# A change to a kernel

A Trainium2 kernel in raw Bass. Each change is traced through the code before it is run; then its result is given, and at the end why.

## The inputs

From the reference program:

~~~python
kernel_name = 'mk_decoder_postln_d1_seqx_r4_33bc7c'
~~~

The reference program's inputs, by name, type and shape:

~~~text
x: float32 [16, 256, 256]
ctx_2048: float32 [16, 77, 512]
L0_attn_Wqkv: float32 [256, 768]
L0_attn_Wproj: float32 [256, 256]
L0_attn_bproj: float32 [256]
L0_xattn_w_qkv: float32 [768, 256]
L0_xattn_w_proj: float32 [256, 256]
L0_xattn_b_proj: float32 [256]
L0_ffn_router_w: float32 [8, 256]
L0_ffn_router_b: float32 [8]
L0_ffn_gate_w: float32 [8, 1024, 256]
L0_ffn_up_w: float32 [8, 1024, 256]
L0_ffn_down_w: float32 [8, 256, 1024]
~~~

## The kernel

This version passes the check below. Parts that the changes do not touch are left out, as marked.

~~~python
import concourse.bass as bass
from concourse import mybir
from contextlib import ExitStack
B, N, C, H, D = 16, 256, 256, 16, 16
NCTX = 77
BAND = 8
P = 128
TT = N // P
KT = C // P
WIN = P + BAND
W0 = [0, N - WIN]
NK = N + NCTX
EPS = 1e-5
SCALE = float(D) ** -0.5
NE, F = 8, 1024
FM = F // P
TM = 384
# ... lines 18 to 20 left out
SPARE = NE * CAP
NSPARE = NTILE - 2 * B * N // TM
NSLOT = SPARE + NSPARE * TM
LEVELS = (B * N + TM - 1) // TM
# ... lines 25 to 33 stand in the diff
    def __init__(self, s, par, half, low, high):
        self.s, self.par, self.half, self.low, self.high = s, par, half, low, high
    def since(self, n):
        return self.low >= n
    def before(self, n):
        return self.high < n
def steps(eng, body, total=B, front=4, back=2, chain=None, per_pair=0):
    for s in range(front):
        body(Step(s, s % 2, s // 2, s, s))
    pairs = (total - front - back) // 2
    start = chain.at if chain else 0
    with eng.Fori(0, pairs) as i:
        if chain:
            chain.at, chain.inside = i * per_pair + start, 0
        for par in range(2):
            body(Step(i * 2 + (front + par), par, i + front // 2, front + par, total - back - 2 + par))
        if chain:
            assert chain.inside == per_pair, chain.inside
    if chain:
        chain.at, chain.inside = start + pairs * per_pair, None
    for s in range(total - back, total):
        body(Step(s, s % 2, s // 2, s, s))
def alone(eng):
    eng.nop(nofuse=True)
class Chain:
    def __init__(self, eng, sem):
        self.eng, self.sem, self.at, self.inside = eng, sem, 0, None
    def link(self, ins, apart=False):
        self.at = self.at + 1
        if self.inside is not None:
            self.inside += 1
        ins.then_inc(self.sem, 1)
# ... lines 66 to 72 stand in the diff
    with ctx:
        def sb(name, shape, dt=fp32):
            return ctx.enter_context(nc.sbuf_tensor(name, shape, dt))
        def sem(name):
# ... lines 77 to 99 stand in the diff
        def _(sp):
            sp.dma_start(w[:], hbm["wqkv"].rearrange("(k p) n -> p k n", p=P)).then_inc(weights_loaded, 16)
# ... lines 102 to 120 stand in the diff
                        for k in range(KT):
                            last = nc.tensor.matmul(ps[st.par][b][:, m * N:(m + 1) * N],
                                                    w[:, k, b * C + m * P:b * C + (m + 1) * P],
                                                    xT[:, st.par, k], start=(k == 0), stop=(k == KT - 1))
                    last.then_inc(filled, 1)
                for t in range(TT):
                    for k in range(KT):
                        last = nc.tensor.matmul(ps[st.par][2][:, t * C:(t + 1) * C],
                                                xT[:, st.par, k, t * P:(t + 1) * P], w[:, k, 2 * C:],
                                                start=(k == 0), stop=(k == KT - 1))
                last.then_inc(v_filled, 1)
# ... lines 132 to 196 stand in the diff
    u = "c_" if cross else "b_"
    keys = NK if cross else N
    qd, kd, vd = (hbm[n + ("2" if cross else "1")] for n in "qkv")
# ... lines 200 to 203 left out
    chunks = 3 if cross else 2
    ctx = ExitStack()
    with ctx:
        def sb(name, shape, dt=fp32):
            return ctx.enter_context(nc.sbuf_tensor(u + name, shape, dt))
        def sem(name):
# ... lines 210 to 218 stand in the diff
        nm = sb("nm", [P, 2, H, TT])
# ... lines 220 to 248 stand in the diff
            idxf = sb("idxf", [P, TT, 2])
            hot = sb("hot", [P, TT * 2, NE])
# ... lines 251 to 256 left out
            pick = sb("pick", [P, TT * 2, NE])
            slotf = sb("slotf", [P, TT * 2])
# ... lines 259 to 265 stand in the diff
        st_bank = [bank(f"st{i}") for i in range(2)]
        tl_bank = bank("tl")
# ... lines 268 to 282 stand in the diff
        tr_filled, tr_drained = sem("tr_filled"), sem("tr_drained")
        dve_seq, act_seq, pool_seq = sem("dve_seq"), sem("act_seq"), sem("pool_seq")
# ... lines 285 to 291 left out
        else:
            q_filled, k_filled, v_filled = sem("q_filled"), sem("k_filled"), sem("v_filled")
            high_ready, res_ready = sem("high_ready"), sem("res_ready")
            v_drained, planes_ready = sem("v_drained"), sem("planes_ready")
            p_stored = sem("p_stored")
        block = ctx.enter_context(nc.Block())
        def tail(body, st):
            if st.since(1):
# ... lines 300 to 324 stand in the diff
                sp.dma_start(resid[:, par], x_in[bass.ds(s, 1)].rearrange("a (t p) n -> p (a t) n", p=P)
                             ).then_inc(rest_loaded[par], 16)
# ... lines 327 to 343 stand in the diff
                             ).then_inc(x_stored[st.par], 16)
            def store_projected(st):
                sp.wait_ge(planes_ready, st.s * 2 + 2)
                for b, name in ((0, "q2"), (1, "k2")):
                    sp.dma_start(hbm[name][bass.ds(st.s, 1), :, :, 0:N].rearrange(
                        "a l (m p) t -> p (a l) m t", p=P), planes[:, b].rearrange(
                        "p l (m t) -> p l m t", m=KT)).then_inc(p_stored, 16)
                sp.wait_ge(v_drained, st.s + 1)
                alone(sp)
# ... lines 353 to 369 stand in the diff
                    sp.wait_ge(pv_filled, st.s * UNITS + UNITS)
                    alone(sp)
# ... lines 372 to 380 left out
            for par in range(2):
# ... lines 382 to 401 stand in the diff
                        for t in range(TT):
                            last = nc.tensor.matmul(
                                out[:, t * WIN:(t + 1) * WIN], qs[0:ROWS, st.par, h, t * P:(t + 1) * P],
# ... lines 405 to 407 left out
            def scores(st, pair):
                if pair == 0:
                    pe.wait_ge(nm_loaded[st.par], st.half * 48 + 48)
                for e in range(2):
                    h = pair * 2 + e
                    if st.since(1) or h >= 2:
                        pe.wait_ge(st_drained, st.s * H + (h - 1))
# ... lines 415 to 427 left out
                    last.then_inc(st_filled, 1)
# ... lines 429 to 436 left out
            def weigh(st, g):
                if g == 0:
                    pe.wait_ge(rest_loaded[st.par], (st.half + 1) * (3 if cross else 2) * 16)
                pe.wait_ge(st_drained, st.s * H + (g + 1) * HU)
                if cross:
                    pe.wait_ge(tl_drained, st.s * (H // 2) + (g + 1) * (HU // 2))
                if st.since(1) or g >= 1:
                    pe.wait_ge(pv_drained, st.s * UNITS + g)
# ... lines 445 to 456 left out
                last.then_inc(pv_filled, 1)
            def turn_maxima(st):
                pe.wait_ge(nmp_ready, st.s + 1)
                if st.since(2):
                    pe.wait_ge(rk_drained if cross else res_ready, st.s - 1 if cross else st.s * 2 - 2)
                alone(pe)
                out = m1[0:3 * H, 0:N // 2].bitcast(bf16)
                for t in range(TT):
                    last = nc.tensor.transpose(out[:, t * P:(t + 1) * P],
# ... lines 466 to 472 stand in the diff
                    for g in range(UNITS):
                        last = nc.tensor.matmul(m0[:, t * C:(t + 1) * C], on[:, g, t * P:(t + 1) * P], wp[:, g],
                                                start=(g == 0), stop=(g == UNITS - 1))
                last.then_inc(op_filled, 1)
            def turn_x(st):
                pe.wait_ge(xn_ready, st.s + 1)
                if st.before(B - 1):
                    pe.wait_ge(nm_drained, st.s + 2)
                else:
                    pe.wait_ge(nm_drained, B)
# ... lines 483 to 487 left out
            def project_next(st):
                pe.wait_ge(tr_drained, st.s + 1)
                pe.wait_ge(op_drained, st.s + 1)
                for b, out, filled in ((0, m0, q_filled), (1, m1, k_filled)):
# ... lines 492 to 496 left out
                    last.then_inc(filled, 1)
                pe.wait_ge(res_ready, st.s * 2 + 1)
# ... lines 499 to 519 left out
            first = Step(0, 0, 0, 0, 0)
# ... lines 521 to 551 left out
        @block.scalar
# ... lines 553 to 559 stand in the diff
                    act.wait_ge(pv_filled, st.s * UNITS + (g - 1))
                for e in range(2):
                    h = pair * 2 + e
                    act.wait_ge(st_filled, st.s * H + (h + 1))
                    nc.scalar.activation(pm[:, g % 2, h % HU], st_bank[e][:, 0:wide], ACT.Exp,
                                         scale=SCALE).then_inc(st_drained, 1)
                if cross:
                    act.wait_ge(tl_filled, st.s * (H // 2) + (pair + 1))
                    nc.scalar.activation(pt[:, g % 2, pair % 2 * 2:pair % 2 * 2 + 2], tl_bank[0:NCTX].rearrange(
                        "p (e t) -> p e t", e=2), ACT.Exp, scale=SCALE).then_inc(tl_drained, 1)
            def drain_maxima(st):
                act.wait_ge(nm_filled, st.s + 1)
# ... lines 572 to 577 stand in the diff
                    act.wait_ge(lg_filled if cross else v_filled, st.s)
                nc.scalar.copy(xnT[:].rearrange("p k t -> p (k t)"), m1[:]).then_inc(tr_drained, 1)
# ... lines 580 to 589 stand in the diff
            def gates(st):
# ... lines 591 to 596 left out
            drain_maxima(Step(0, 0, 0, 0, 0))
            def step(st):
# ... lines 599 to 607 left out
                if st.before(B - 1):
                    drain_maxima(Step(st.s + 1, 1 - st.par, st.half + st.par, st.low + 1, st.high + 1))
# ... lines 610 to 615 left out
            else:
                high(last)
# ... lines 618 to 637 stand in the diff
                    dve.wait_ge(nmp_ready, st.s - 1)
                for n in range(first, first + share[part]):
                    dve.wait_ge(sm_filled, st.s * tiles + (n + 1))
                    if cross:
                        h, t = n // TT, n % TT
                        nc.vector.reduce_max(nm[:, st.par, h, t:t + 1], sm_bank[n % 2][:, 0:NK], AX.X,
                                             negate=True).then_inc(sm_drained, 1)
# ... lines 645 to 659 stand in the diff
                nc.vector.tensor_tensor(y[:, st.par].rearrange("p t n -> p (t n)"), m0[:],
# ... lines 661 to 669 left out
            def norm(st):
# ... lines 671 to 676 left out
                if st.since(2):
                    dve.wait_ge(x_stored[st.par], st.half * 16)
                    dve.wait_ge(tr_filled, st.s - 1)
                    if cross:
                        dve.wait_ge(scattered[st.par], st.half * 64)
# ... lines 682 to 685 left out
            def residue(st):
                for b, out in ((0, m0), (1, m1)):
# ... lines 688 to 694 stand in the diff
                nc.vector.tensor_tensor(logit[:].rearrange("p t e -> p (t e)"), m0[:, 0:TT * NE],
                                        rb[:].rearrange("p t e -> p (t e)"), ALU.add).then_inc(lg_drained, 1)
# ... lines 697 to 704 left out
                nc.vector.tensor_tensor(gap[:], top[:, :, 1], top[:, :, 0], ALU.subtract).then_inc(gap_ready, 1)
# ... lines 706 to 737 left out
            first = Step(0, 0, 0, 0, 0)
# ... lines 739 to 761 left out
            else:
                residue(last)
# ... lines 764 to 770 stand in the diff
                    pool.wait_ge(nm_filled, st.s - 1)
                alone(pool)
# ... lines 773 to 776 left out
                nc.gpsimd.tensor_tensor(nmp[:, st.par, :, 2], nmr[:, st.par], nmp[:, st.par, :, 1],
                                        ALU.subtract).then_inc(nmp_ready, 1)
            def low(st):
                for b in range(2):
                    pool.wait_ge(res_ready, st.s * 2 + (b + 1))
# ... lines 782 to 789 stand in the diff
                alone(pool)
# ... lines 791 to 809 left out
def experts(nc, hbm, kept):
    fp32, i32 = mybir.dt.float32, mybir.dt.int32
    ALU, ACT, AX = mybir.AluOpType, mybir.ActivationFunctionType, mybir.AxisListType
    ctx = ExitStack()
    with ctx:
        def sb(name, shape, dt=fp32):
            return ctx.enter_context(nc.sbuf_tensor("e_" + name, shape, dt))
        def sem(name):
            return ctx.enter_context(nc.semaphore("e_" + name))
        def bank(name):
            return ctx.enter_context(nc.psum_tensor("e_" + name, [P, 512], fp32))
        const = sb("const", [P, NCONST])
# ... lines 822 to 846 left out
        const_loaded, map_ready, padded = sem("const_loaded"), sem("map_ready"), sem("padded")
# ... lines 848 to 855 left out
        block = ctx.enter_context(nc.Block())
# ... lines 857 to 859 left out
        def _(sp):
# ... lines 861 to 863 left out
            for e in range(NE):
                row = sp.value_load(tail_of[0:1, e:e + 1], min_val=0, max_val=SPARE - TM)
# ... lines 866 to 869 left out
            def row(st):
                return sp.value_load(row_of[0:1, bass.ds(st.s, 1)], min_val=0, max_val=NSLOT - TM)
            def store(st):
                sp.wait_ge(y_ready, st.s + 1)
                alone(sp)
                sp.dma_start(slots("ys", st.s * TM), y[:, st.par]).then_inc(y_stored[st.par], 16)
# ... lines 876 to 967 left out
            chain.link(nc.vector.tensor_tensor(tailf[:], kept["count"][0:1], table(REGION, NE)[0:1], ALU.add))
# ... lines 969 to 992 left out
def combine(nc, hbm, kept):
    fp32, u32 = mybir.dt.float32, mybir.dt.uint32
    ALU, ACT = mybir.AluOpType, mybir.ActivationFunctionType
    ctx = ExitStack()
    with ctx:
        def sb(name, shape, dt=fp32):
            return ctx.enter_context(nc.sbuf_tensor("o_" + name, shape, dt))
        def sem(name):
            return ctx.enter_context(nc.semaphore("o_" + name))
# ... lines 1002 to 1016 left out
        eps = sb("eps", [P, 1])
        eps_set, region_loaded = sem("eps_set"), sem("region_loaded")
        x_loaded = [sem(f"x_loaded{i}") for i in range(2)]
# ... lines 1020 to 1022 left out
        stored = [sem(f"stored{i}") for i in range(2)]
        dve_seq, act_seq = sem("dve_seq"), sem("act_seq")
        block = ctx.enter_context(nc.Block())
# ... lines 1026 to 1028 left out
        def _(sp):
            sp.dma_start(region[:], hbm["const"][:, REGION:REGION + NE]).then_inc(region_loaded, 16)
            def step(st):
# ... lines 1032 to 1034 left out
                if st.since(2):
                    before = Step(st.s - 2, st.par, st.half - 1, st.low - 2, st.high - 2)
# ... lines 1037 to 1069 left out
        def _(dve):
# ... lines 1071 to 1111 left out
            def norm(st):
# ... lines 1113 to 1118 left out
                if st.since(2):
                    dve.wait_ge(stored[st.par], st.half * 16)
# ... lines 1121 to 1133 left out
def program(nc, hbm):
    fp32, bf16 = mybir.dt.float32, mybir.dt.bfloat16
    def scratch(name, shape, dt=fp32):
        hbm[name] = nc.dram_tensor("scratch_" + name, shape, dt, kind="Internal").ap()
# ... lines 1138 to 1143 left out
    scratch("x1", [B, N, C])
    scratch("x2", [B, N, C])
# ... lines 1146 to 1158 stand in the diff
        combine(nc, hbm, kept)
def constants():
# ... lines 1161 to 1165 left out
    for t in range(TT):
        apart = np.abs(t * P + p - (W0[t] + np.arange(WIN)))
# ... lines 1168 to 1174 left out
def kernel(x, ctx_2048, L0_attn_Wqkv, L0_attn_Wproj, L0_attn_bproj, L0_xattn_w_qkv, L0_xattn_w_proj,
           L0_xattn_b_proj, L0_ffn_router_w, L0_ffn_router_b, L0_ffn_gate_w, L0_ffn_up_w, L0_ffn_down_w):
    import numpy as np
    import concourse.bacc as bacc
# ... lines 1179 to 1184 stand in the diff
    def down(a):
        a = np.asarray(a).reshape(NE, C, FM, P)
# ... lines 1187 to 1196 stand in the diff
        "const": constants(),
    }
    nc = bacc.Bacc("TRN2", target_bir_lowering=False, num_devices=1)
    hbm = {n: nc.dram_tensor("in_" + n, a.shape, mybir.dt.from_np(a.dtype), kind="ExternalInput").ap()
           for n, a in arrays.items()}
    hbm["out"] = nc.dram_tensor("out_x", [B, N, C], mybir.dt.float32, kind="ExternalOutput").ap()
# ... lines 1203 to 1205 left out
~~~

## The check

Each version is built for the chip and then run in the instruction-level simulator with its race detector on. The run must end, and the outputs must be finite and agree with the reference within bounds. A version can fail by a data race, a semaphore race, a deadlock, NaN or inf, wrong values, a read of memory that it has not written, or a refusal by the build. The simulator fills memory that was never written with NaN and refuses most reads of bytes that still belong to an earlier tile. The race detector takes semaphore waits and drains, with what follows from them, as order. Queue order serves between TensorE's matmuls and transposes, except in the row-tile case below; on another engine it does not order a compute instruction's write after an earlier compute instruction's read, whatever the distance. It also counts as data races, when nothing orders them, two engines on one PSUM bank and 32-partition quadrant, reads included; two matmuls from different row tiles of one tiling mode into one bank and quadrant; and two Pool instructions in which different Q7 cores both read or both write the same 16 partitions, the cores being counted from each operand's start partition. A wait on an engine's compute instruction covers its earlier compute instructions. Most reads of SBUF or PSUM bytes last written under another tensor's name are refused, padding included.

## Change 1, to the kernel above

~~~diff
--- before.py
+++ after.py
@@ -25,9 +25,9 @@
 NTOK = B * N // P
 UNITS, HU = 4, 4
 MASKED = -1e30
-QSPLIT = [0, 0, 0, 1, 1, 2]
-KSPLIT = [0, 1, 2, 0, 1, 0]
-ROWS = len(QSPLIT) * D
+PLANES = {"q": [(0, 3), (0, 2), (0, 1)], "k": [(0, 3), (1, 3), (2, 3)]}
+ROWS = 6 * D
+HALVES = 2
 SIZES = [P, P, TT * WIN, NE, NE * LEVELS, NE * NE, NTILE * NE, NE]
 IDENT, UPPER, MASK, EXPERT, LEVEL, LOWER, TILE, REGION, NCONST = [sum(SIZES[:i]) for i in range(9)]
 class Step:
@@ -66,7 +66,9 @@
         self.eng.wait_ge(self.sem, self.at)
         if apart:
             alone(self.eng)
-def project_first(nc, hbm):
+def kept_at(b, plane):
+    return 2 - plane if b else plane
+def project_first(nc, hbm, kept):
     fp32, bf16 = mybir.dt.float32, mybir.dt.bfloat16
     ALU = mybir.AluOpType
     ctx = ExitStack()
@@ -77,23 +79,20 @@
             return ctx.enter_context(nc.semaphore(name))
         w = sb("a_w", [P, KT, 3 * C])
         xT = sb("a_xT", [P, 2, KT, N])
-        cT = sb("a_cT", [P, 2, KT, NCTX])
+        cT = sb("a_cT", [P, 2, KT * NCTX])
         res = sb("a_res", [P, 2, 2, KT * N])
         planes = sb("a_planes", [P, 2, 2, 3, KT * N], bf16)
         cres = sb("a_cres", [P, 2, KT * NCTX])
         cplanes = sb("a_cplanes", [P, 2, 3, KT * NCTX], bf16)
-        va = sb("a_va", [P, 2, TT, H, 2 * D])
+        vo = sb("a_vo", [P, 2, TT, H, 2 * D])
         ps = [[ctx.enter_context(nc.psum_tensor(f"a_ps{a}{b}", [P, 512], fp32)) for b in range(3)]
               for a in range(2)]
-        weights_loaded = sem("a_weights_loaded")
+        weights_loaded, kept_loaded, zeroed = sem("a_weights_loaded"), sem("a_kept_loaded"), sem("a_zeroed")
         x_loaded = [sem(f"a_x_loaded{i}") for i in range(2)]
         ones_set = sem("a_ones_set")
         q_filled, k_filled, v_filled = sem("a_q_filled"), sem("a_k_filled"), sem("a_v_filled")
-        high_ready = sem("a_high_ready")
-        v_ready = sem("a_v_ready")
-        res_ready = sem("a_res_ready")
-        planes_ready = sem("a_planes_ready")
-        pool_seq = sem("a_pool_seq")
+        high_ready, res_ready, mid_ready = sem("a_high_ready"), sem("a_res_ready"), sem("a_mid_ready")
+        v_ready, low_ready = sem("a_v_ready"), sem("a_low_ready")
         stored = [sem(f"a_stored{i}") for i in range(2)]
         block = ctx.enter_context(nc.Block())
         @block.sync
@@ -102,19 +101,42 @@
             def load(st):
                 if st.since(2):
                     sp.wait_ge(v_filled, st.s - 1)
-                    sp.wait_ge(planes_ready, st.s * 2 - 2)
+                    sp.wait_ge(low_ready, st.s * 3 - 3)
+                    alone(sp)
                 sp.dma_start(xT[:, st.par], hbm["xT"][bass.ds(st.s, 1)].rearrange("a (k p) t -> p (a k) t", p=P)
                              ).then_inc(x_loaded[st.par], 16)
-                sp.dma_start(cT[:, st.par], hbm["ctxT"][bass.ds(st.s, 1), 0:C].rearrange(
-                    "a (k p) t -> p (a k) t", p=P)).then_inc(x_loaded[st.par], 16)
+                sp.dma_start(cT[:, st.par].rearrange("p (k t) -> p k t", k=KT),
+                             hbm["ckT"][bass.ds(st.s, 1)].rearrange("a (k p) t -> p (a k) t", p=P)
+                             ).then_inc(x_loaded[st.par], 16)
+                if st.since(2):
+                    store(Step(st.s - 2, st.par, st.half - 1, st.low - 2, st.high - 2))
+            def store(st):
+                for b, name in ((0, "q1"), (1, "k1")):
+                    sp.wait_ge(low_ready, st.s * 3 + (b + 2))
+                    alone(sp)
+                    sp.dma_start(hbm[name][bass.ds(st.s, 1)].rearrange("a l (m p) t -> p (a l) m t", p=P),
+                                 planes[:, st.par, b].rearrange("p l (m t) -> p l m t", m=KT)
+                                 ).then_inc(stored[st.par], 16)
+                sp.dma_start(hbm["k2"][bass.ds(st.s, 1), :, :, N:].rearrange("a l (m p) t -> p (a l) m t", p=P),
+                             cplanes[:, st.par].rearrange("p l (m t) -> p l m t", m=KT)
+                             ).then_inc(stored[st.par], 16)
+                sp.wait_ge(v_ready, st.s + 1)
+                alone(sp)
+                sp.dma_start(hbm["v1"][bass.ds(st.s, 1)].rearrange("a (t p) n -> p (a t) n", p=P),
+                             vo[:, st.par].rearrange("p t h d -> p t (h d)")).then_inc(stored[st.par], 16)
             steps(sp, load)
+            for s in range(B - 2, B):
+                store(Step(s, s % 2, s // 2, s, s))
+            for par in range(2):
+                sp.wait_ge(stored[par], 64 * B // 2)
+            sp.wait_ge(kept_loaded, 16 * kept["loads"])
         @block.tensor
         def _(pe):
             pe.wait_ge(weights_loaded, 16)
             def project(st):
                 pe.wait_ge(x_loaded[st.par], st.half * 32 + 32)
                 if st.since(2):
-                    pe.wait_ge(res_ready, st.s * 2 - 2)
+                    pe.wait_ge(res_ready, st.s * 3 - 3)
                     pe.wait_ge(v_ready, st.s - 1)
                 for b, filled in ((0, q_filled), (1, k_filled)):
                     for m in range(KT):
@@ -132,65 +154,72 @@
             steps(pe, project)
         @block.scalar
         def _(act):
+            for j in range(HU):
+                for name in ("wp1", "wp2"):
+                    if j == 0:
+                        act.wait_ge(zeroed, 1 if name == "wp1" else 2)
+                    act.dma_start(kept[name][32 * j:32 * j + D], hbm[name].rearrange(
+                        "(a j d) n -> j d a n", j=HU, d=D)[j]).then_inc(kept_loaded, 16)
+            act.dma_start(kept["wp1"][D:D + 1, 0], hbm["bp1"]).then_inc(kept_loaded, 16)
+            act.dma_start(kept["wp2"][D:D + 1, 0], hbm["bp2"]).then_inc(kept_loaded, 16)
+            act.dma_start(kept["wx"][:], hbm["wx"].rearrange("(k p) n -> p k n", p=P)).then_inc(kept_loaded, 16)
+            act.dma_start(kept["const"][:], hbm["const"]).then_inc(kept_loaded, 16)
+            act.dma_start(kept["rw"][:], hbm["rw"].rearrange("(k p) e -> p k e", p=P)).then_inc(kept_loaded, 16)
+            for t in range(TT):
+                act.dma_start(kept["rb"][:, t], hbm["rb"].to_broadcast([P, NE])).then_inc(kept_loaded, 16)
             act.wait_ge(ones_set, 1)
-            def high(st):
+            def split(st):
                 if st.since(2):
                     act.wait_ge(stored[st.par], st.half * 64)
-                act.wait_ge(q_filled, st.s + 1)
-                nc.scalar.copy(planes[:, st.par, 0, 0], ps[st.par][0][:]).then_inc(high_ready, 1)
-                act.wait_ge(k_filled, st.s + 1)
-                nc.scalar.copy(planes[:, st.par, 1, 0], ps[st.par][1][:]).then_inc(high_ready, 1)
+                act.wait_ge(x_loaded[st.par], st.half * 32 + 32)
+                nc.scalar.copy(cplanes[:, st.par, kept_at(1, 0)], cT[:, st.par]).then_inc(high_ready, 1)
+                for b, filled in ((0, q_filled), (1, k_filled)):
+                    act.wait_ge(filled, st.s + 1)
+                    nc.scalar.copy(planes[:, st.par, b, kept_at(b, 0)], ps[st.par][b][:]).then_inc(high_ready, 1)
+                act.wait_ge(res_ready, st.s * 3 + 1)
+                nc.scalar.copy(cplanes[:, st.par, kept_at(1, 1)], cres[:, st.par]).then_inc(mid_ready, 1)
+                for b in range(2):
+                    act.wait_ge(res_ready, st.s * 3 + (b + 2))
+                    nc.scalar.copy(planes[:, st.par, b, kept_at(b, 1)], res[:, st.par, b]).then_inc(mid_ready, 1)
                 act.wait_ge(v_filled, st.s + 1)
-                nc.scalar.copy(va[:, st.par, :, :, 0:D],
+                nc.scalar.copy(vo[:, st.par, :, :, 0:D],
                                ps[st.par][2][:].rearrange("p (t h d) -> p t h d", t=TT, h=H)).then_inc(v_ready, 1)
-            steps(act, high)
+            steps(act, split)
         @block.vector
         def _(dve):
-            nc.vector.memset(va[:, :, :, :, D:], 1.0).then_inc(ones_set, 1)
-            def residue(st):
+            nc.vector.memset(vo[:, :, :, :, D:], 1.0).then_inc(ones_set, 1)
+            def split(st):
+                dve.wait_ge(high_ready, st.s * 3 + 1)
+                nc.vector.tensor_tensor(cres[:, st.par], cT[:, st.par], cplanes[:, st.par, kept_at(1, 0)],
+                                        ALU.subtract).then_inc(res_ready, 1)
                 for b in range(2):
-                    dve.wait_ge(high_ready, st.s * 2 + (b + 1))
-                    if st.since(2):
-                        dve.wait_ge(planes_ready, st.s * 2 - 2)
-                    nc.vector.tensor_tensor(res[:, st.par, b], ps[st.par][b][:], planes[:, st.par, b, 0],
-                                            ALU.subtract).then_inc(res_ready, 1)
-            steps(dve, residue)
+                    dve.wait_ge(high_ready, st.s * 3 + (b + 2))
+                    nc.vector.tensor_tensor(res[:, st.par, b], ps[st.par][b][:],
+                                            planes[:, st.par, b, kept_at(b, 0)], ALU.subtract).then_inc(res_ready, 1)
+                dve.wait_ge(mid_ready, st.s * 3 + 1)
+                nc.vector.tensor_tensor(cplanes[:, st.par, kept_at(1, 2)], cres[:, st.par],
+                                        cplanes[:, st.par, kept_at(1, 1)], ALU.subtract).then_inc(low_ready, 1)
+                for b in range(2):
+                    dve.wait_ge(mid_ready, st.s * 3 + (b + 2))
+                    nc.vector.tensor_tensor(planes[:, st.par, b, kept_at(b, 2)], res[:, st.par, b],
+                                            planes[:, st.par, b, kept_at(b, 1)], ALU.subtract).then_inc(low_ready, 1)
+            steps(dve, split)
+            dve.wait_ge(kept_loaded, 16 * kept["loads"])
+            const = kept["const"]
+            nc.vector.tensor_copy(kept["identb"][:], const[:, IDENT:IDENT + P])
+            nc.vector.tensor_copy(kept["trib"][:], const[:, UPPER:UPPER + P])
+            nc.vector.tensor_copy(kept["maskb"][:].rearrange("p t n -> p (t n)"), const[:, MASK:MASK + TT * WIN])
+            for i in range(2 * TT):
+                nc.vector.tensor_copy(kept["iota4"][:, i], const[:, EXPERT:EXPERT + NE])
         @block.gpsimd
         def _(pool):
-            chain = Chain(pool, pool_seq)
-            def low(st):
-                pool.wait_ge(x_loaded[st.par], st.half * 32 + 32)
-                if st.since(2):
-                    pool.wait_ge(stored[st.par], st.half * 64)
-                alone(pool)
-                c = cT[:, st.par].rearrange("p k t -> p (k t)")
-                chain.link(nc.gpsimd.tensor_copy(cplanes[:, st.par, 0], c))
-                chain.link(nc.gpsimd.tensor_tensor(cres[:, st.par], c, cplanes[:, st.par, 0], ALU.subtract),
-                           apart=True)
-                chain.link(nc.gpsimd.tensor_copy(cplanes[:, st.par, 1], cres[:, st.par]))
-                nc.gpsimd.tensor_tensor(cplanes[:, st.par, 2], cres[:, st.par], cplanes[:, st.par, 1],
-                                        ALU.subtract).then_inc(planes_ready, 1)
-                for b in range(2):
-                    pool.wait_ge(res_ready, st.s * 2 + (b + 1))
-                    alone(pool)
-                    chain.link(nc.gpsimd.tensor_copy(planes[:, st.par, b, 1], res[:, st.par, b]))
-                    last = nc.gpsimd.tensor_tensor(planes[:, st.par, b, 2], res[:, st.par, b],
-                                                   planes[:, st.par, b, 1], ALU.subtract)
-                last.then_inc(planes_ready, 1)
-                pool.wait_ge(planes_ready, st.s * 2 + 2)
-                pool.wait_ge(v_ready, st.s + 1)
-                for b, name in ((0, "q1"), (1, "k1")):
-                    pool.dma_start(hbm[name][bass.ds(st.s, 1)].rearrange("a l (m p) t -> p (a l) m t", p=P),
-                                   planes[:, st.par, b].rearrange("p l (m t) -> p l m t", m=KT)
-                                   ).then_inc(stored[st.par], 16)
-                pool.dma_start(hbm["k2"][bass.ds(st.s, 1), :, :, N:].rearrange("a l (m p) t -> p (a l) m t", p=P),
-                               cplanes[:, st.par].rearrange("p l (m t) -> p l m t", m=KT)
-                               ).then_inc(stored[st.par], 16)
-                pool.dma_start(hbm["v1"][bass.ds(st.s, 1)].rearrange("a (t p) n -> p (a t) n", p=P),
-                               va[:, st.par].rearrange("p t h d -> p t (h d)")).then_inc(stored[st.par], 16)
-            steps(pool, low, chain=chain, per_pair=10)
-            for par in range(2):
-                pool.wait_ge(stored[par], 64 * B // 2)
+            nc.gpsimd.memset(kept["wp1"][:], 0.0).then_inc(zeroed, 1)
+            nc.gpsimd.memset(kept["wp2"][:], 0.0).then_inc(zeroed, 1)
+            nc.gpsimd.memset(kept["ks"][ROWS:ROWS + 3], 1.0)
+            nc.gpsimd.memset(kept["va"][:, :, :, :, D:], 1.0)
+            nc.gpsimd.memset(kept["onesb"][:], 1.0)
+            nc.gpsimd.memset(kept["eps"][:], EPS)
+            nc.gpsimd.memset(kept["count"][:], 0.0)
 def attention(nc, hbm, kept, cross):
     fp32, bf16, i32, u32 = mybir.dt.float32, mybir.dt.bfloat16, mybir.dt.int32, mybir.dt.uint32
     ALU, ACT, AX = mybir.AluOpType, mybir.ActivationFunctionType, mybir.AxisListType
@@ -210,9 +239,7 @@
             return ctx.enter_context(nc.semaphore(u + name))
         def bank(name):
             return ctx.enter_context(nc.psum_tensor(u + name, [P, 512], fp32))
-        qs = sb("qs", [ROWS + 3, 2, H, N], bf16)
-        ks = sb("ks", [ROWS + 3, 2, H, keys], bf16)
-        va = sb("va", [P, 2, chunks, H, 2 * D])
+        qs, ks, va = kept["qs"], kept["ks"], kept["va"]
         resid = sb("resid", [P, 2, TT, C])
         pm = sb("pm", [P, 2, HU, wide])
         pt = sb("pt", [NCTX, 2, HU, N]) if cross else None
@@ -220,29 +247,22 @@
         nmr = sb("nmr", [P, 2, TT, H])
         nmp = sb("nmp", [P, 2, TT, 3, H], bf16)
         nmT = sb("nmT", [3 * H, 2, N], bf16)
-        den = sb("den", [P, N])
-        rden = sb("rden", [P, N])
+        turned = sb("turned", [P, 2, N])
+        rden = sb("rden", [P, 2, N // 32, 1])
         on = sb("on", [P, UNITS, N])
-        wp = sb("wp", [P, UNITS, C])
+        wp = kept["wp2" if cross else "wp1"]
         y = sb("y", [P, 2, TT, C])
         stats = sb("stats", [P, TT, 6])
         mv = sb("mv", [P, 2, TT, 2])
         lnv = sb("lnv", [P, 2, TT])
         rstd = sb("rstd", [P, 2, TT])
         newton = sb("newton", [P, 2, TT])
-        eps = sb("eps", [P, 1])
         xn = sb("xn", [P, 2, TT, C])
         xnT = sb("xnT", [P, KT, N])
-        const = sb("const", [P, NCONST])
-        identb = sb("identb", [P, P], bf16)
-        maskb = sb("maskb", [P, TT, WIN], bf16)
+        const, identb, maskb, eps = kept["const"], kept["identb"], kept["maskb"], kept["eps"]
         ident = const[:, IDENT:IDENT + P]
         if cross:
-            rw = sb("rw", [P, KT, NE])
-            rb = sb("rb", [P, TT, NE])
-            trib = sb("trib", [P, P], bf16)
-            onesb = sb("onesb", [P, P], bf16)
-            iota4 = sb("iota4", [P, 2 * TT, NE])
+            rw, rb, trib, onesb, iota4 = (kept[n] for n in ("rw", "rb", "trib", "onesb", "iota4"))
             logit = sb("logit", [P, TT, NE])
             top = sb("top", [P, TT, 8])
             topi = sb("topi", [P, TT, 8], u32)
@@ -259,7 +279,7 @@
             slot = sb("slot", [P, 2, TT * 2], u32)
             base = kept["count"]
         else:
-            w = sb("w", [P, KT, 3 * C])
+            w = kept["wx"]
             res = sb("res", [P, 2, KT * N])
             planes = sb("planes", [P, 2, 3, KT * N], bf16)
             vo = sb("vo", [P, TT, H, 2 * D])
@@ -268,15 +288,14 @@
         sm_bank = [bank(f"sm{i}") for i in range(2)]
         pv_bank = bank("pv")
         m0, m1 = bank("m0"), bank("m1")
-        const_loaded, weights_loaded = sem("const_loaded"), sem("weights_loaded")
-        zeroed, setup_done = sem("zeroed"), sem("setup_done")
-        qk_loaded = [[sem(f"qk_loaded{a}{b}") for b in range(UNITS)] for a in range(2)]
+        ones_set = sem("ones_set")
+        qk_loaded = [[sem(f"qk_loaded{a}{b}") for b in range(HALVES)] for a in range(2)]
         nm_loaded = [sem(f"nm_loaded{i}") for i in range(2)]
         rest_loaded = [sem(f"rest_loaded{i}") for i in range(2)]
         sm_filled, sm_drained = sem("sm_filled"), sem("sm_drained")
         st_filled, st_drained = sem("st_filled"), sem("st_drained")
         tl_filled, tl_drained = sem("tl_filled"), sem("tl_drained")
-        pv_filled, pv_drained = sem("pv_filled"), sem("pv_drained")
+        pv_filled, pv_drained, on_ready = sem("pv_filled"), sem("pv_drained"), sem("on_ready")
         nmp_ready, nm_filled, nm_drained = sem("nmp_ready"), sem("nm_filled"), sem("nm_drained")
         op_filled, op_drained = sem("op_filled"), sem("op_drained")
         stats_ready, rstd_ready, xn_ready = sem("stats_ready"), sem("rstd_ready"), sem("xn_ready")
@@ -300,25 +319,15 @@
                 body(Step(st.s - 1, 1 - st.par, st.half - (1 - st.par), st.low - 1, st.high - 1))
         @block.sync
         def _(sp):
-            sp.dma_start(const[:], hbm["const"]).then_inc(const_loaded, 16)
-            sp.wait_ge(zeroed, 1)
-            for j in range(HU):
-                sp.dma_start(wp[32 * j:32 * j + D], hbm["wp2" if cross else "wp1"].rearrange(
-                    "(a j d) n -> j d a n", j=HU, d=D)[j]).then_inc(weights_loaded, 16)
-            sp.dma_start(wp[D:D + 1, 0], hbm["bp2" if cross else "bp1"]).then_inc(weights_loaded, 16)
-            if cross:
-                sp.dma_start(rw[:], hbm["rw"].rearrange("(k p) e -> p k e", p=P)).then_inc(weights_loaded, 16)
-                for t in range(TT):
-                    sp.dma_start(rb[:, t], hbm["rb"].to_broadcast([P, NE])).then_inc(weights_loaded, 16)
-            else:
-                sp.dma_start(w[:], hbm["wx"].rearrange("(k p) n -> p k n", p=P)).then_inc(weights_loaded, 16)
-            def load_qk(s, par, g):
-                hs = slice(g * HU, g * HU + HU)
-                for split, dst, src in ((QSPLIT, qs, qd), (KSPLIT, ks, kd)):
-                    for r, pl in enumerate(split):
-                        sp.dma_start(dst[r * D:r * D + D, par, hs],
-                                     src[bass.ds(s, 1), pl, g * HU * D:(g + 1) * HU * D].rearrange(
-                                         "a (h d) t -> d (a h) t", h=HU)).then_inc(qk_loaded[par][g], 16)
+            def load_qk(s, par, half):
+                hs = slice(half * H // HALVES, (half + 1) * H // HALVES)
+                for name, dst, src, n in (("q", qs, qd, N), ("k", ks, kd, keys)):
+                    view, row = src.rearrange("s l (d h) t -> s (l d) h t", h=H), 0
+                    for lo, hi in PLANES[name]:
+                        sp.dma_start(dst[row:row + (hi - lo) * D, par, hs, 0:n],
+                                     view[bass.ds(s, 1), lo * D:hi * D, hs].rearrange("a p h t -> p (a h) t")
+                                     ).then_inc(qk_loaded[par][half], 16)
+                        row += (hi - lo) * D
             def load_rest(s, par):
                 sp.dma_start(va[:, par, 0:TT].rearrange("p t h d -> p t (h d)"),
                              vd[bass.ds(s, 1)].rearrange("a (t p) n -> p (a t) n", p=P)).then_inc(rest_loaded[par], 16)
@@ -327,17 +336,10 @@
                 if cross:
                     sp.dma_start(va[0:NCTX, par, TT, :, 0:D], hbm["ctx"][bass.ds(s, 1), :, C:].rearrange(
                         "a p (h d) -> p (a h) d", h=H)).then_inc(rest_loaded[par], 16)
-            def load_nm(st):
-                sp.wait_ge(nm_drained, st.s + 1)
-                for pl in range(3):
-                    sp.dma_start(qs[ROWS + pl:ROWS + pl + 1, st.par], nmT[pl * H:pl * H + H, st.par]
-                                 ).then_inc(nm_loaded[st.par], 16)
-            sp.wait_ge(setup_done, 2)
             for s in range(2):
-                for g in range(UNITS):
-                    load_qk(s, s, g)
+                for half in range(HALVES):
+                    load_qk(s, s, half)
                 load_rest(s, s)
-            load_nm(Step(0, 0, 0, 0, 0))
             def store_x(st):
                 sp.wait_ge(xn_ready, st.s + 1)
                 sp.dma_start(x_out[bass.ds(st.s, 1)].rearrange("a (t p) n -> p (a t) n", p=P), xn[:, st.par]
@@ -353,17 +355,15 @@
                 sp.dma_start(hbm["v2"][bass.ds(st.s, 1)].rearrange("a (t p) n -> p (a t) n", p=P),
                              vo[:].rearrange("p t h d -> p t (h d)")).then_inc(p_stored, 16)
             def step(st):
-                for g in range(UNITS):
+                for half in range(HALVES):
                     if st.before(B - 2):
                         if cross:
-                            sp.wait_ge(tl_filled, st.s * (H // 2) + (g + 1) * (HU // 2))
+                            sp.wait_ge(tl_filled, st.s * (H // 2) + (half + 1) * (H // 2 // HALVES))
                         else:
-                            sp.wait_ge(st_filled, st.s * H + (g + 1) * HU)
-                        load_qk(st.s + 2, st.par, g)
-                    if g == 0:
+                            sp.wait_ge(st_filled, st.s * H + (half + 1) * (H // HALVES))
+                        load_qk(st.s + 2, st.par, half)
+                    if half == 0:
                         tail(store_x, st)
-                if st.before(B - 1):
-                    load_nm(Step(st.s + 1, 1 - st.par, st.half + st.par, st.low + 1, st.high + 1))
                 if not cross:
                     tail(store_projected, st)
                 if st.before(B - 2):
@@ -382,20 +382,18 @@
                 sp.wait_ge(x_stored[par], 16 * B // 2)
         @block.tensor
         def _(pe):
-            pe.wait_ge(weights_loaded, (HU + 1 + (1 + TT if cross else 1)) * 16)
-            pe.wait_ge(setup_done, 3)
             def maxima(st, part):
                 first = sum(share[:part])
                 for n in range(first, first + share[part]):
                     h, t = (n // TT, n % TT) if cross else (n, 0)
-                    if n == first or (h % HU == 0 and t == 0):
-                        pe.wait_ge(qk_loaded[st.par][h // HU], (st.half + 1) * 2 * len(QSPLIT) * 16)
+                    if h % (H // HALVES) == 0 and (n % TT == 0 or not cross):
+                        pe.wait_ge(qk_loaded[st.par][h // (H // HALVES)], (st.half + 1) * 6 * 16)
                     if st.since(1) or n >= 2:
                         pe.wait_ge(sm_drained, st.s * tiles + (n - 1))
                     out = sm_bank[n % 2]
                     if cross:
                         last = nc.tensor.matmul(out[:, 0:NK], qs[0:ROWS, st.par, h, t * P:(t + 1) * P],
-                                                ks[0:ROWS, st.par, h], start=True, stop=True)
+                                                ks[0:ROWS, st.par, h, 0:NK], start=True, stop=True)
                     else:
                         nc.tensor.matmul(out[:, 0:TT * WIN], identb[:], maskb[:], start=True, stop=False,
                                          skip_group_check=True)
@@ -466,7 +464,7 @@
                                                nmp[:, st.par, t].rearrange("p l h -> p (l h)"), identb[:])
                 last.then_inc(nm_filled, 1)
             def project(st):
-                pe.wait_ge(pv_drained, st.s * UNITS + UNITS)
+                pe.wait_ge(on_ready, st.s * UNITS + UNITS)
                 if st.since(1):
                     pe.wait_ge(lg_drained if cross else v_drained, st.s)
                 for t in range(TT):
@@ -553,7 +551,6 @@
         def _(act):
             chain = Chain(act, act_seq)
             nc.scalar.preload_act_table_set("natural_log_exp_and_others")
-            act.wait_ge(setup_done, 3)
             def probabilities(st, pair):
                 g = pair // 2
                 if pair % 2 == 0 and (st.since(1) or g >= 2):
@@ -572,6 +569,10 @@
                 if st.since(2):
                     act.wait_ge(nm_loaded[st.par], st.half * 48)
                 nc.scalar.copy(nmT[:, st.par], m1[0:3 * H, 0:N // 2].bitcast(bf16)).then_inc(nm_drained, 1)
+                act.wait_ge(nm_drained, st.s + 1)
+                for pl in range(3):
+                    act.dma_start(qs[ROWS + pl:ROWS + pl + 1, st.par], nmT[pl * H:pl * H + H, st.par]
+                                  ).then_inc(nm_loaded[st.par], 16)
             def drain_x(st):
                 act.wait_ge(tr_filled, st.s + 1)
                 if st.since(1):
@@ -580,10 +581,12 @@
             def high(st):
                 if st.since(1):
                     act.wait_ge(p_stored, st.s * 48)
+                else:
+                    act.wait_ge(ones_set, 1)
                 act.wait_ge(q_filled, st.s + 1)
-                nc.scalar.copy(planes[:, 0, 0], m0[:]).then_inc(high_ready, 1)
+                nc.scalar.copy(planes[:, 0, kept_at(0, 0)], m0[:]).then_inc(high_ready, 1)
                 act.wait_ge(k_filled, st.s + 1)
-                nc.scalar.copy(planes[:, 1, 0], m1[:]).then_inc(high_ready, 1)
+                nc.scalar.copy(planes[:, 1, kept_at(1, 0)], m1[:]).then_inc(high_ready, 1)
                 act.wait_ge(v_filled, st.s + 1)
                 nc.scalar.copy(vo[:, :, :, 0:D], m0[:].rearrange("p (t h d) -> p t h d", t=TT, h=H)
                                ).then_inc(v_drained, 1)
@@ -618,20 +621,8 @@
         @block.vector
         def _(dve):
             chain = Chain(dve, dve_seq)
-            nc.vector.memset(ks[ROWS:ROWS + 3], 1.0).then_inc(setup_done, 1)
-            nc.vector.memset(va[:, :, :, :, D:], 1.0).then_inc(setup_done, 1)
-            dve.wait_ge(const_loaded, 16)
-            nc.vector.tensor_copy(identb[:], const[:, IDENT:IDENT + P])
-            nc.vector.tensor_copy(maskb[:].rearrange("p t n -> p (t n)"), const[:, MASK:MASK + TT * WIN])
-            if cross:
-                nc.vector.memset(base[:], 0.0)
-                nc.vector.memset(onesb[:], 1.0)
-                nc.vector.tensor_copy(trib[:], const[:, UPPER:UPPER + P])
-                for i in range(2 * TT):
-                    nc.vector.tensor_copy(iota4[:, i], const[:, EXPERT:EXPERT + NE])
-            else:
-                nc.vector.memset(vo[:, :, :, D:], 1.0)
-            nc.vector.memset(eps[:], EPS).then_inc(setup_done, 1)
+            if not cross:
+                nc.vector.memset(vo[:, :, :, D:], 1.0).then_inc(ones_set, 1)
             def maxima(st, part):
                 first = sum(share[:part])
                 if part == 0 and st.since(2):
@@ -645,15 +636,17 @@
                     else:
                         nc.vector.reduce_max(nm[:, st.par, n], sm_bank[n % 2][:, 0:TT * WIN].rearrange(
                             "p (t n) -> p t n", t=TT), AX.X, negate=True).then_inc(sm_drained, 1)
-            swap = [i % D + D for i in range(2 * D)]
             def normalize(st, g):
                 dve.wait_ge(pv_filled, st.s * UNITS + (g + 1))
-                alone(dve)
-                chain.link(nc.vector.stream_shuffle(den[:], pv_bank[:, 0:N], swap))
-                chain.link(nc.vector.reciprocal(rden[:], den[:]))
+                nc.vector.transpose(turned[:, 0], pv_bank[:, 0:N]).then_inc(pv_drained, 1)
+                dve.wait_ge(pv_drained, st.s * UNITS + (g + 1))
+                block = turned[:, 0].rearrange("p (b r) -> p b r", r=32)
+                chain.link(nc.vector.reciprocal(rden[:, 0], block[:, :, D:D + 1]))
+                chain.link(nc.vector.tensor_tensor(turned[:, 1].rearrange("p (b r) -> p b r", r=32), block,
+                                                   rden[:, 0].to_broadcast([P, N // 32, 32]), ALU.mult))
                 if g == 0 and st.since(1):
                     dve.wait_ge(op_filled, st.s)
-                nc.vector.tensor_tensor(on[:, g], pv_bank[:, 0:N], rden[:], ALU.mult).then_inc(pv_drained, 1)
+                nc.vector.transpose(on[:, g], turned[:, 1]).then_inc(on_ready, 1)
             def residual(st):
                 dve.wait_ge(op_filled, st.s + 1)
                 dve.wait_ge(rest_loaded[st.par], (st.half + 1) * (3 if cross else 2) * 16)
@@ -688,7 +681,7 @@
                     dve.wait_ge(high_ready, st.s * 2 + (b + 1))
                     if st.since(1):
                         dve.wait_ge(planes_ready, st.s * 2)
-                    nc.vector.tensor_tensor(res[:, b], out[:], planes[:, b, 0], ALU.subtract
+                    nc.vector.tensor_tensor(res[:, b], out[:], planes[:, b, kept_at(b, 0)], ALU.subtract
                                             ).then_inc(res_ready, 1)
             def choose(st):
                 dve.wait_ge(lg_filled, st.s + 1)
@@ -764,7 +757,6 @@
         @block.gpsimd
         def _(pool):
             chain = Chain(pool, pool_seq)
-            nc.gpsimd.memset(wp[:], 0.0).then_inc(zeroed, 1)
             def split_maxima(st):
                 pool.wait_ge(sm_drained, st.s * tiles + tiles)
                 if st.since(2):
@@ -782,8 +774,9 @@
                     if st.since(1) and b == 0:
                         pool.wait_ge(p_stored, st.s * 48)
                     alone(pool)
-                    chain.link(nc.gpsimd.tensor_copy(planes[:, b, 1], res[:, b]))
-                    nc.gpsimd.tensor_tensor(planes[:, b, 2], res[:, b], planes[:, b, 1], ALU.subtract
+                    chain.link(nc.gpsimd.tensor_copy(planes[:, b, kept_at(b, 1)], res[:, b]))
+                    nc.gpsimd.tensor_tensor(planes[:, b, kept_at(b, 2)], res[:, b], planes[:, b, kept_at(b, 1)],
+                                            ALU.subtract
                                             ).then_inc(planes_ready, 1)
             def scatter(st):
                 pool.wait_ge(slot_ready, st.s + 1)
@@ -1146,13 +1139,25 @@
     scratch("xs", [NSLOT, C])
     scratch("ys", [NTILE * TM, C])
     with ExitStack() as ctx:
+        def keep(name, shape, dt=fp32):
+            return ctx.enter_context(nc.sbuf_tensor(name, shape, dt))
         kept = {
+            "qs": keep("qs", [ROWS + 3, 2, H, N], bf16),
+            "ks": keep("ks", [ROWS + 3, 2, H, NK], bf16),
+            "va": keep("va", [P, 2, TT + 1, H, 2 * D]),
+            "wp1": keep("wp1", [P, UNITS, C]), "wp2": keep("wp2", [P, UNITS, C]),
+            "wx": keep("wx", [P, KT, 3 * C]),
+            "const": keep("const", [P, NCONST]), "identb": keep("identb", [P, P], bf16),
+            "maskb": keep("maskb", [P, TT, WIN], bf16), "eps": keep("eps", [P, 1]),
+            "rw": keep("rw", [P, KT, NE]), "rb": keep("rb", [P, TT, NE]),
+            "trib": keep("trib", [P, P], bf16), "onesb": keep("onesb", [P, P], bf16),
+            "iota4": keep("iota4", [P, 2 * TT, NE]), "loads": 2 * HU + 5 + TT,
             "slot": ctx.enter_context(nc.sbuf_tensor("slots", [P, B * TT * 2], fp32)),
             "gate": ctx.enter_context(nc.sbuf_tensor("gates", [P, B * TT * 2], fp32)),
             "skip": ctx.enter_context(nc.sbuf_tensor("skips", [P, NE], fp32)),
             "count": ctx.enter_context(nc.sbuf_tensor("counts", [P, NE], fp32)),
         }
-        project_first(nc, hbm)
+        project_first(nc, hbm, kept)
         attention(nc, hbm, kept, cross=False)
         attention(nc, hbm, kept, cross=True)
         experts(nc, hbm, kept)
@@ -1179,6 +1184,12 @@
     from concourse.bass_utils import run_bass_kernel_spmd
     def lay(a, *order):
         return np.ascontiguousarray(np.transpose(np.asarray(a), order))
+    def heads_last(a, axis):
+        shape = a.shape
+        a = a.reshape(*shape[:axis], H, D, *shape[axis + 1:])
+        return np.ascontiguousarray(np.swapaxes(a, axis, axis + 1)).reshape(shape)
+    def qkv(a):
+        return np.concatenate([heads_last(a[:, :C], 1), heads_last(a[:, C:2 * C], 1), a[:, 2 * C:]], axis=1)
     def up(a):
         a = np.asarray(a).reshape(NE, F, KT, P)
         return np.ascontiguousarray(a.transpose(0, 3, 2, 1).reshape(NE, P, KT * F))
@@ -1187,10 +1198,10 @@
         return np.ascontiguousarray(a.transpose(0, 3, 2, 1).reshape(NE, P, FM * C))
     arrays = {
         "x": np.ascontiguousarray(x), "xT": lay(x, 0, 2, 1),
-        "ctx": np.ascontiguousarray(ctx_2048), "ctxT": lay(ctx_2048, 0, 2, 1),
-        "wqkv": np.ascontiguousarray(L0_attn_Wqkv), "wp1": np.ascontiguousarray(L0_attn_Wproj),
+        "ctx": np.ascontiguousarray(ctx_2048), "ckT": heads_last(np.transpose(np.asarray(ctx_2048)[:, :, :C], (0, 2, 1)), 1),
+        "wqkv": qkv(np.asarray(L0_attn_Wqkv)), "wp1": np.ascontiguousarray(L0_attn_Wproj),
         "bp1": np.asarray(L0_attn_bproj).reshape(1, C),
-        "wx": lay(L0_xattn_w_qkv, 1, 0), "wp2": lay(L0_xattn_w_proj, 1, 0),
+        "wx": qkv(np.transpose(np.asarray(L0_xattn_w_qkv), (1, 0))), "wp2": lay(L0_xattn_w_proj, 1, 0),
         "bp2": np.asarray(L0_xattn_b_proj).reshape(1, C),
         "rw": lay(L0_ffn_router_w, 1, 0), "rb": np.asarray(L0_ffn_router_b).reshape(1, NE),
         "wg": up(L0_ffn_gate_w), "wu": up(L0_ffn_up_w), "wd": down(L0_ffn_down_w),
~~~

### Trace

1. Hunks in order.
- Constants: `PLANES`, `ROWS = 96`, `HALVES = 2` replace the split lists.
- `kept_at` reverses the plane order for k.
- `project_first`: flat `cT`, `vo`, new semaphores `kept_loaded`, `zeroed`, `mid_ready`, `low_ready`.
- SP takes over the stores, two steps late.
- PE: `res_ready` is counted in threes.
- ACT loads the kept tensors and makes high and mid planes. DVE makes `res`, `cres`, the low planes and the constant copies. Pool only memsets.
- `attention`: `qs`, `ks`, `va`, `wp`, `w` and constants come from `kept`; new `turned`, `on_ready`, `ones_set`; `rden` is reshaped; `qk_loaded` is per half.
- `load_qk` is six DMAs; `load_nm` moves into ACT's `drain_maxima`; the setup waits go.
- `project` waits on `on_ready`; `normalize` becomes transpose, reciprocal, multiply, transpose.
- `residue`, `low` and `high` use `kept_at`.
- `program` allocates `kept`; the host reorders q and k columns to (d h).

2. Kept loads. `"loads": 2 * HU + 5 + TT` is 15. The DMAs are 8 for `wp`, two biases, `wx`, `const`, `rw` and two `rb`: 15, so both waits for 240 need every one. `wp1` loads follow `zeroed` 1 and `wp2` loads follow `zeroed` 2. The biases go to partition 16, outside rows `32*j:32*j+16`. Closed by the count.

3. SP counts in `project_first`. Each step adds 3 to `low_ready`: cplanes first, then b=0, then b=1. `load(2)` waits for `2*3-3 = 3`, all of step 0's DVE work, which covers the reads of `cT[:,0]`. `store(0)` waits for 2, then 3; the `k2` store needs 1. `store(15)` waits for 47 and 48, and the total is 48. Four stores give 64 per step, matching `st.half * 64` and the final 512. ACT step 2 waits for `stored[0] >= 64`, which SP issues in `load(2)`, depending only on step 0. No cycle arises.

4. `x_loaded` and `stored` increments. `load(s+2)` follows `low_ready` of step s, which follows ACT's wait on `x_loaded` through `high_ready`, and `v_filled` follows PE's wait. `store(s)` follows `low_ready` of step s, so ACT's wait on `stored` at step s comes first. Both semaphores are ordered.

5. Reuse in `split`. Does DVE at step s+2 overwrite `res` while its own low subtract of step s, or ACT's mid copy, still reads it? It waits on `high_ready` of s+2; ACT waited on `stored`; SP waited on `low_ready` of s before storing. That chain covers both readers and also the writes to the low planes. PE at step 2 waits for `res_ready >= 3` and `v_ready >= 1` before refilling `ps`. On banks `ps[par][0]` and `ps[par][1]`, DVE reads after `high_ready`, so ACT has left them; only ACT reads bank 2. Nothing is open here.

6. Block boundary. The Pool memsets of `ks` rows 96 to 98, `va`, `onesb`, `eps`, `count` and the DVE constant copies carry no increment. Their order against `attention` rests on the end of the `Block`; the Trainium skill does not say what that end does, and no printed line decides it. The bytes are written under the names later read. `va` now has 3 chunks, and the memset covers column `D:` of all three.

7. Values. q rows hold planes 0,1,2,0,1,0. k is stored reversed, so slots (0,3),(1,3),(2,3) hold planes 2,1,0,1,0,0. The pairs are (0,2),(1,1),(2,0),(0,1),(1,0),(0,0), the same six products as the old lists. The view `s (l d) h t` matches `heads_last`. The DMAs fill 48, 32 and 16 rows, 96 in all. Six DMAs per half give 96, matching `(st.half + 1) * 6 * 16`. PE waits at h=0 and h=8. The slicing of the wider `ks` in `scores` is in lines left out.

8. `load_qk(s+2, par, half)` waits for `st_filled >= s*16 + 8`, then `+16`, so the heads it overwrites have been scored. It closes as written.

9. `qs` rows 96 to 98 are now written from ACT. `drain_maxima(s)` waits on `nm_filled`, copies, waits on its own `nm_drained`, then issues three DMAs (48). The previous reader is `scores(s-2)`. ACT runs `drain_maxima(s)` in step s-1, after its `st_filled` waits of step s-2 up to `(s-2)*16+16`, and in cross the `tl_filled` waits. Those waits order the DMA behind the reads.

10. `normalize`, values. The Trainium skill, "VectorE: DVE Perf Modes", states that DVE transposes 32×32 blocks independently. Column 16 of each turned block is then the denominator, the multiply scales all 32 columns, and the second transpose restores the layout with 1.0 in row 16 for the bias. PE's `weigh` waits on `pv_drained`, now raised by the only PSUM reader, so the bank is safe.

11. `normalize`, order on DVE. Group g issues T1 (reads `pv_bank`, writes `turned[:,0]`), a wait on `pv_drained`, R (writes `rden`), a chain wait, M (reads `turned[:,0]` and `rden`, writes `turned[:,1]`), a chain wait, then T2 (reads `turned[:,1]`, writes `on[:,g]`, increments `on_ready`). T1 of g+1 overwrites `turned[:,0]` after the chain wait on M. Does M of g+1 overwrite `turned[:,1]` before T2 of g has read it? DVE never waits on `on_ready`, and queue order alone does not count. But `dve.wait_ge(pv_drained, st.s * UNITS + (g + 1))` waits on T1 of g+1, a later DVE compute instruction than T2 of g, and a wait on an engine's compute instruction covers its earlier compute instructions. For s=0, g=1 the value is 2, raised by that T1; for s=15, g=3 it is 64. The same wait covers R against M of g. `on[:,0]` waits on `op_filled >= s`; later groups follow that wait in the same stream. `project` waits for `on_ready >= 4s+4`. The suspicion closes.

12. Chain count. `normalize` has two links before and after the change, and the Pool `low` has one, so `per_pair` still holds.

13. Removed waits. `ones_set` now guards the first `high`, after which `store_projected` waits on `v_drained`, so the `vo` ones are ordered. The old `act.wait_ge(setup_done, 3)` guarded only tensors that are now written in the earlier block.

14. Space. Per partition, `kept` now holds `qs` 16384, `ks` 21312, `va` 12288, `wp` 8192, `wx` 6144, small tensors about 2 KiB and `const` about 3 to 4 KiB: near 70 KiB, live through `experts` as well. `project_first` adds about 46 KiB and fits. The buffer list of `experts` is left out, so its total cannot be formed.

15. Legality. The Pool memset starts at partition 96 with 3 partitions in SBUF. Could it clash with neighbours by core count? `ks` rows 96 to 98 are written by the core counted 0 from that start, while the neighbouring full-height memsets of `wp2` and `va` write partitions 96 to 111 from core 6. The check counts two Pool instructions in which different Q7 cores both write the same 16 partitions as a race. No wait or drain lies between `memset(kept["wp2"])`, `memset(kept["ks"][ROWS:ROWS + 3])` and `memset(kept["va"]...)`; Pool never waits on `zeroed`. In the passing version the `ks` memset ran on DVE, so this pairing is new and present on every schedule.

16. Weighing. Counts, values and the `normalize` reuse close. The unordered Pool memsets of step 15 stand at the start of the first block and should be flagged as a data race. Only a build refusal, from space in `experts` or the PSUM-source transpose, would come earlier, and no printed line shows one. The forecast is a data race.

Verdict before the run: it fails with a data race (chance of passing: 14 in 100).

### Result

The version failed with a data race.

~~~text
RaceCondition: Serialization hazard (Pool instruction with Q7 core 6 writing SBUF partitions 96-111 then Pool instruction with Q7 core 0 writing SBUF partitions 96-111): the earlier instruction is Pool instruction #6 and engine Pool is only synchronized with Pool instructions through #4 when the current instruction issues; two Q7 cores both reading, or both writing, the same 16 SBUF partitions at the same time can corrupt data and hang the Pool engine (seen on trn2 hardware). Make the Pool engine wait for the earlier instruction's completion before it issues the current one.
Earlier instruction:
I-715 :  PL Memset out=[dt.float32@wp2_set:[[1024, 128], [1, 1024]]] mode=Const constant=0  update:S[a_zeroed]++1
Current instruction:
I-716 :  PL Memset out=[dt.bfloat16@ks_set+1022976:[[10656, 3], [1, 10656]]] mode=Const constant=16256 
~~~

## Trying a fix

Step 15 found it: I-715 is `memset(kept["wp2"][:], 0.0)`, whose core 6 writes partitions 96-111; I-716 is the `ks` memset, whose core 0 starts at partition 96. Pool is synchronized only through #4, not #6. DVE removes both this pairing and the one with `va`.

~~~diff
--- before.py
+++ after.py
@@ -188,4 +188,5 @@
         @block.vector
         def _(dve):
+            nc.vector.memset(kept["ks"][ROWS:ROWS + 3], 1.0)
             nc.vector.memset(vo[:, :, :, :, D:], 1.0).then_inc(ones_set, 1)
             def split(st):
@@ -216,5 +217,4 @@
             nc.gpsimd.memset(kept["wp1"][:], 0.0).then_inc(zeroed, 1)
             nc.gpsimd.memset(kept["wp2"][:], 0.0).then_inc(zeroed, 1)
-            nc.gpsimd.memset(kept["ks"][ROWS:ROWS + 3], 1.0)
             nc.gpsimd.memset(kept["va"][:, :, :, :, D:], 1.0)
             nc.gpsimd.memset(kept["onesb"][:], 1.0)
~~~

Every Pool memset left in `project_first` starts at partition 0, so each core keeps its own 16 partitions. The `ks` memset returns to DVE, where the earlier version had it, and precedes the increment of `ones_set`; no count changes. A second fault may still show: order across the blocks, the new transposes in `normalize`, or unprinted lines. The printed counts close, so a pass is more likely than not. Chance of passing: 77 in 100.

The patched version passed the check.

The pass confirms that moving the `ks` memset to DVE clears the reported hazard; the patched version was not run on a chip. It cures the fault without an added wait: the Pool memsets left in `project_first` all start at partition 0. It gives up the move of that memset to Pool, and `ones_set` now also covers it. The pairing with `va` goes by the same move and was never reported alone.

## Why change 1 failed

The rule that decides the case comes from the check: Pool's cores are counted from each operand's start partition, and two different cores may not both read, or both write, one group of 16 partitions unordered. Sharing no bytes is no defence. Before the change, Pool had one setup memset per `attention` call, of `wp`, and the `ks` rows were set on DVE, which this rule does not reach.

The Trainium skill, "GPSIMD Engine Reference", confirms that consecutive Pool instructions are no barrier between cores. The message reports corruption and hangs seen on trn2.

The trace in hindsight. Step 15 decided it.

Step 13 is false in "guarded only tensors that are now written in the earlier block": that wait also covered the `vo` ones memset, which stays in `attention` behind `ones_set`.

Step 14 is false in "adds about 46 KiB": the buffers sum to 43224 bytes, about 42 KiB.

Step 12 miscounts in "the Pool `low` has one": the link stands inside `for b in range(2)`, so a call makes two, before and after the change, and its conclusion holds. Step 8 gives only the self-attention wait; with `cross` set, `load_qk` waits on `tl_filled`.

The build accepted the space and the PSUM-source transpose. The patched version keeps the `normalize` reuse, the ACT-issued `qs` DMAs and the increment-free DVE constant copies, so the checker objects to none. Step 9 rested on left-out step order; steps 6, 7 and 14 left unseen matters open.

To carry over. When an instruction is added to Pool, count the cores from each operand's start partition, and compare it with every Pool instruction that no completion wait or drain separates from it. Where different cores both read, or both write, one group of 16 partitions, order the two by such a wait or drain or move one to another engine, even when the tensors share no bytes.
